# A change to a kernel

A Trainium2 kernel in raw Bass. Each change is traced through the code before it is run; then its result is given, and at the end why.

## The inputs

The reference program's inputs, by name, type and shape:

~~~text
x: float32 [16, 128, 256]
ctx_512: float32 [16, 128, 128]
itok_BxS2xS_0_7: int32 [16, 128, 128]
L0_attn_W_Q: float32 [16, 256, 64]
L0_attn_b_Q: float32 [16, 64]
L0_attn_W_K: float32 [16, 256, 64]
L0_attn_b_K: float32 [16, 64]
L0_attn_W_V: float32 [16, 256, 64]
L0_attn_b_V: float32 [16, 64]
L0_attn_W_O: float32 [16, 64, 256]
L0_attn_b_O: float32 [256]
L0_xattn_proj_in: float32 [8, 512, 256]
L0_xattn_proj_out: float32 [8, 256, 512]
L0_ffn_router_w: float32 [256, 16]
L0_ffn_wg_r: float32 [16, 256, 64]
L0_ffn_wu_r: float32 [16, 256, 64]
L0_ffn_wd_r: float32 [16, 64, 256]
L0_ffn_wg_s: float32 [2, 256, 128]
L0_ffn_wu_s: float32 [2, 256, 128]
L0_ffn_wd_s: float32 [2, 128, 256]
L1_attn_Wqkv: float32 [256, 768]
L1_attn_Wproj: float32 [256, 256]
L1_attn_bproj: float32 [256]
L1_xattn_Wq: float32 [256, 256]
L1_xattn_bq: float32 [256]
L1_xattn_Wk: float32 [128, 256]
L1_xattn_bk: float32 [256]
L1_xattn_Wv: float32 [128, 256]
L1_xattn_bv: float32 [256]
L1_xattn_Wo: float32 [256, 256]
L1_xattn_bo: float32 [256]
L1_ffn_gate_w: float32 [8, 256]
L1_ffn_gate_b: float32 [8]
L1_ffn_rms_w: float32 [8]
L1_ffn_w1: float32 [8, 256, 512]
L1_ffn_b1: float32 [8, 512]
L1_ffn_w2: float32 [8, 512, 256]
L1_ffn_b2: float32 [8, 256]
~~~

## The kernel

This version passes the check below. Parts that the changes do not touch are left out, as marked.

~~~python
import concourse.bass as bass
from concourse import mybir
DT = mybir.dt
F32, F32R, BF16, I32 = DT.float32, DT.float32r, DT.bfloat16, DT.int32
ACT = mybir.ActivationFunctionType
ALU = mybir.AluOpType
AX = mybir.AxisListType
P = 128
B, S, D = 16, 128, 256
DC = D // P
GB = 4
NG = B // GB
GT = GB * S
H = 16
QH = 4
NQ = GB * H // QH
E_OUT, E_HID = 8, 512
HC = E_HID // P
R_N, R_MID, SH_HID = 16, 64, 256
FC = (SH_HID + R_N * R_MID) // P
SC = SH_HID // P
LN_EPS = 1e-5
NEG = -float(2 ** 30)
C1 = 1
RAW = 1024
class Region:
    def __init__(self, nc, start, size):
        self.nc, self.start, self.at, self.end = nc, start, start, start + size
    def place(self, name, shape, dt):
        size = 1
        for n in shape[1:]:
            size *= n
        size = (size * (2 if dt == BF16 else 4) + 31) // 32 * 32
        t = self.nc.alloc_sbuf_tensor_at(name, shape, dt, offset=self.at)
        self.at += size
        assert self.at <= self.end, (name, self.at - self.start)
        return t
# ... lines 38 to 41 left out
class Attn:
    def __init__(self, tag, stage, hd, scale, mask, cross):
        self.tag, self.stage, self.hd, self.scale, self.mask, self.cross = tag, stage, hd, scale, mask, cross
        self.width = H * hd
        self.nch = self.width // P
        self.hpc = P // hd
        self.copies = self.hpc // 2
        self.vh = max(1, self.width // GT)
        self.vn = self.width // self.vh
        self.nz = (self.nch + 3) // 4
        self.zc = self.nch // self.nz
        self.fg = DC + 2 * self.nch + GB * self.vh
        self.qk = DC + 2 * self.nch
        self.fe = GB * (self.nz + 1)
        self.links = 2 * NQ + 2 * GB + (1 if cross else 0)
# ... lines 57 to 61 left out
    def of_quad(self, t, q):
        g, half = divmod(q, 2)
        if self.copies == 1:
            return t.rearrange("p (g i r e) -> p g r i e", g=2, i=QH, r=2)[:, g, half]
        return t.rearrange("p (g i e) -> p g i e", g=4, i=QH)[:, q]
def split3(nc, out, wh, wl, xh, xl, start, stop, **kw):
    nc.tensor.matmul(out, wh, xh, start=start, stop=False, **kw)
    nc.tensor.matmul(out, wh, xl, start=False, stop=False, **kw)
    return nc.tensor.matmul(out, wl, xh, start=False, stop=stop, **kw)
def program(nc, x_in, ctxT_in, itokT_in, w_a1, w_e1i, w_e1o, w_ffn, w_a4, w_a5, w_e6i, w_e6o,
# ... lines 72 to 81 left out
    X = keep.place("X", [P, B, D], F32)
    raw = [keep.place(f"raw{i}", [P, RAW], F32) for i in range(2)]
    ident = keep.place("ident", [P, P], F32)
# ... lines 85 to 89 left out
    gates = keep.place("gates", [P, B, E_OUT], F32)
    head8 = keep.place("head8", [P, 2, 4], F32)
    head = keep.place("head", [P, 4], F32)
    rw_h = keep.place("rw_h", [P, 48], F32R)
    rw_l = keep.place("rw_l", [P, 48], F32R)
    mx = keep.place("mx", [P, 2, QH], F32)
    negm = keep.place("negm", [P, 2, QH], F32)
    rec = keep.place("rec", [P, QH], F32)
    stats = keep.place("stats", [P, B, 6], F32)
    mv = keep.place("mv", [P, B, 2], F32)
    veps = keep.place("veps", [P, B], F32)
    rstd = keep.place("rstd", [P, B], F32)
    mhalf = keep.place("mhalf", [P, B], F32)
# ... lines 103 to 108 left out
    ps = nc.alloc_psum_tensor("ps", [P, 8, GT], F32)
# ... lines 110 to 116 left out
    wA5 = pair(r1c, "wA5", [P, 1536])
    slots6 = [pair(r1c, f"w6_{i}", [P, 2 * RAW]) for i in range(2)]
# ... lines 119 to 121 left out
    ctxg1 = r3a.place("ctxg1", [P, GB, S], F32)
    itokg = r3a.place("itokg", [P, GB, S], I32)
    junk = r3a.place("junk", [P, S], F32)
# ... lines 125 to 130 left out
    x_loaded = sem("x_loaded")
# ... lines 132 to 134 left out
    prep_done = sem("prep_done")
    chain = sem("chain")
    waited_sp = sem("waited_sp")
# ... lines 138 to 140 left out
    U_A1, U_E0 = 0, 8
    U_PAIR = 10
    U_A4 = U_PAIR + 6 * 4
    U_A5 = U_A4 + 4
    U_E6 = U_A5 + 2
    U_PAIR6 = U_E6 + 2
    def attn_setup(c):
        t = c.tag
        m = r2.again()
        c.Xs = m.place(t + "Xs", [P, GB, D], F32)
        c.XB = m.place(t + "XB", [P, GB, D], F32)
        c.XT = pair(m, t + "XT", [P, DC, GT])
        c.QT = m.place(t + "QT", [P, c.nch, GT], F32)
        c.KT = m.place(t + "KT", [P, c.nch, c.copies, GT], F32)
        c.V = m.place(t + "V", [P, GB, H, c.hd + 1], F32)
        c.Pr = m.place(t + "Pr", [P, 2, QH, S], F32)
        c.PT = m.place(t + "PT", [P, 2, QH, S], F32)
        c.z = m.place(t + "z", [P, 2, c.width], F32)
        c.zT = pair(m, t + "zT", [P, c.nch, S])
        c.r = m.place(t + "r", [P, 2, D], F32)
# ... lines 161 to 168 stand in the diff
    for c in (A1, A4, A5):
        attn_setup(c)
    def view(w, at, k, n):
        return [t[:, at:at + k * n].rearrange("p (k n) -> p k n", k=k) for t in w]
    A1.wq, A1.wk, A1.wv = (view(wA1, i * 2048, DC, 1024) for i in range(3))
    A1.wo = view(wA1, 3 * 2048, 8, D)
    qkv4 = view(wA4, 0, DC, 768)
    A4.wq, A4.wk, A4.wv = ([t[:, :, i * D:(i + 1) * D] for t in qkv4] for i in range(3))
    A4.wo = view(wA4, 1536, DC, D)
    A5.wq, A5.wk, A5.wv, A5.wo = view(wA5, 0, DC, D), view(wA5, 512, 1, D), view(wA5, 768, 1, D), view(wA5, 1024, DC, D)
# ... lines 179 to 233 stand in the diff
                                 start=True, stop=False)
            for i, (h, ch, half, j) in enumerate(c.heads(q)):
                rows64 = slice(64 * half, 64 * half + 64)
                last = nc.tensor.matmul(bank[:, i * S:(i + 1) * S], c.QT[rows64, ch, b * S:(b + 1) * S],
                                        c.KT[rows64, ch, j, b * S:(b + 1) * S],
# ... lines 239 to 262 stand in the diff
                    ch = f * c.zc + i
                    last = nc.tensor.transpose(bank[:, i * S:(i + 1) * S], c.z[:, b % 2, ch * P:(ch + 1) * P],
                                               ident[:, :])
                last.then_inc(c.s["e_full"], 1)
# ... lines 267 to 442 stand in the diff
        c = Stage()
        c.gelu, c.win, c.wout = gelu, win, wout
        c.first, c.pair0, c.per = first, pair0, per
        m = r2.again()
        c.XT = pair(m, tag + "XT", [P, DC, B * S])
        c.hT = pair(m, tag + "hT", [P, HC, GT])
# ... lines 449 to 458 left out
        c.steps = 14 + B if gelu else 0
# ... lines 460 to 464 left out
    def load_unit(sp, base, k, src, ncols):
        sp.wait_ge(prep_done, base + (k - 1))
        sp.dma_start(raw[k % 2][:, 0:ncols], src).then_inc(raw_loaded[k % 2], 16)
    def split_unit(v, base, k, w, ncols):
        v.wait_ge(raw_loaded[k % 2], (base + (k - k % 2)) * 8 + 16)
        nc.vector.tensor_scalar(w[0], raw[k % 2][:, 0:ncols], 1.0, None, ALU.mult).then_inc(split_hi, 1)
        v.wait_ge(split_hi, base + (k + 1))
        nc.vector.tensor_tensor(w[1], raw[k % 2][:, 0:ncols], w[0].bitcast(F32), ALU.subtract).then_inc(prep_done, 1)
    def cut(w, at, n):
        return [t[:, at:at + n] for t in w]
# ... lines 475 to 531 left out
    def mix_scalar(act, c):
# ... lines 533 to 539 left out
        with act.Fori(0, E_OUT // 2) as i:
            if c.gelu:
                act.wait_ge(c.s["b1_ready"], i + 1)
            for u in range(NU):
                e2, ch = u // (NG * HC), u % HC
                act.wait_ge(c.s["u_full"], i * NU + u + 1)
                if c.gelu:
                    bias = c.b1[:, e2, ch:ch + 1]
# ... lines 548 to 554 left out
            nc.gpsimd.tensor_tensor(c.t2[:, :], c.t1[:, :], mhalf[:, :], ALU.pow).then_inc(c.s["rstd_ready"], 1)
        pool.wait_ge(c.s["ln_var"], 1)
        nc.gpsimd.tensor_tensor(rstd[:, :], veps[:, :], mhalf[:, :], ALU.pow).then_inc(c.s["rstd_ready"], 1)
# ... lines 558 to 592 left out
        v.sem_inc(c.s["g_evac"], 2)
# ... lines 594 to 647 left out
        nc.vector.tensor_scalar(veps[:, :].unsqueeze(2), mv[:, :, 1:2], LN_EPS, None, ALU.add).then_inc(c.s["ln_var"], 1)
# ... lines 649 to 655 left out
    F3.Xs = m.place("f3Xs", [P, GB, D], F32)
    F3.XT = pair(m, "f3XT", [P, DC, GT])
# ... lines 658 to 675 left out
    F_LINKS = 18 + 2 * GB
# ... lines 677 to 690 left out
            nc.gpsimd.tensor_tensor(rstd[:, 0:GB], veps[:, 0:GB], mhalf[:, 0:GB], ALU.pow).then_inc(s["rstd_ready"], 1)
    def ffn_tensor(pe):
# ... lines 693 to 696 left out
        def g_fill(g, k):
            pe.wait_ge(s["g_evac"], g * FG + k + 1)
            return ps[:, 4 + k % 2, :]
# ... lines 700 to 708 left out
        def spread(g, c):
            bank = g_fill(g, DC + 2 + c - SC)
# ... lines 711 to 713 left out
            nc.tensor.matmul(bank, F3.sel[:, c - SC, :], F3.combT[1][:, :], start=False, stop=True).then_inc(s["g_full"], 1)
# ... lines 715 to 726 left out
        with pe.Fori(0, NG) as g:
            pe.wait_ge(s["xs_loaded"], (g + 1) * 16)
            for ch in range(DC):
                bank = g_fill(g, ch)
# ... lines 731 to 733 left out
            bank = g_fill(g, DC)
# ... lines 735 to 740 left out
            for c in range(FC + 2):
                if c < FC:
                    up(g, c)
                if c == SC - 1:
                    bank = g_fill(g, DC + 1)
# ... lines 746 to 753 left out
    def ffn_scalar(act):
        s = F3.s
        act.sem_inc(s["sg_ready"], 2)
        act.sem_inc(s["xt_hi"], C1)
        with act.Fori(0, NG) as g:
# ... lines 759 to 762 left out
            nc.scalar.activation(F3.pr[:, :, 0:R_N], F3.lg[:, :, :], ACT.Exp).then_inc(s["soft_exp"], 1)
            for c in range(FC + 1):
# ... lines 765 to 767 left out
                if c >= 1:
# ... lines 769 to 771 left out
                    else:
                        act.wait_ge(s["g_evac"], g * FG + DC + 2 + w - SC + 3)
                    nc.scalar.activation(F3.hT[0][:, w % 3, :], F3.h32[:, w % 2, :], ACT.Identity).then_inc(s["hi_ready"], 1)
    def ffn_vector(v, link):
        s = F3.s
        v.sem_inc(s["g_evac"], 2)
        v.sem_inc(s["t_done"], 2)
        v.sem_inc(s["r_done"], C1)
        v.sem_inc(s["h_ready"], C1)
# ... lines 781 to 784 left out
        for k in range(4):
            n, at = (768, k * 768) if k < 2 else (256, 1536 + (k - 2) * 256)
            split_unit(v, U_A4, k, cut(wA4, at, n), n)
# ... lines 788 to 794 stand in the diff
                                        ALU.subtract).then_inc(s["g_evac"], 1)
            v.wait_ge(s["g_full"], g * FG + DC + 1)
            lgp = ps[:, 4, 0:GB * R_N].rearrange("p (b e) -> p b e", b=GB)
            link(nc.vector.reduce_max(F3.t1[:, :], lgp, AX.X))
            nc.vector.tensor_tensor(F3.lg[:, :, :], lgp, over(F3.t1[:, :], R_N), ALU.subtract).then_inc(s["g_evac"], 1)
# ... lines 800 to 814 left out
            nc.vector.tensor_tensor(F3.comb[:, :, :], F3.comb[:, :, :], over(F3.t2[:, :], R_N), ALU.mult).then_inc(s["comb_ready"], 1)
            for c in range(FC + 1):
                if c < FC:
                    v.wait_ge(s["sg_ready"], g * FC + c + 3)
                    v.wait_ge(s["h_ready"], g * FC + max(c - 1, 0) + C1)
                    dst = F3.h32 if c < SC else F3.tt
# ... lines 821 to 825 left out
                        nc.vector.tensor_tensor(F3.h32[:, c % 2, :], F3.tt[:, c % 2, :], ps[:, 4 + k % 2, :], ALU.mult).then_inc(s["g_evac"], 1)
                        v.wait_ge(s["g_evac"], g * FG + k + 3)
                if c == SC - 1:
                    v.wait_ge(s["g_full"], g * FG + DC + 2)
                    src = ps[0:R_N, 4 + (DC + 1) % 2, :]
                    link(nc.vector.tensor_copy(F3.combT[0][:, :], src))
                    nc.vector.tensor_tensor(F3.combT[1][:, :], src, F3.combT[0][:, :].bitcast(F32), ALU.subtract).then_inc(s["g_evac"], 1)
                if c >= 1:
                    w = c - 1
                    v.wait_ge(s["hi_ready"], g * FC + w + 1)
                    nc.vector.tensor_tensor(F3.hT[1][:, w % 3, :], F3.h32[:, w % 2, :], F3.hT[0][:, w % 3, :].bitcast(F32),
                                            ALU.subtract).then_inc(s["h_ready"], 1)
            v.wait_ge(s["d_full"], g + 1)
            for j in range(GB):
                acc = ps[:, 6 + j // 2, (j % 2) * D:(j % 2 + 1) * D]
                nc.vector.tensor_tensor(F3.r[:, j, :], acc, X[:, g * GB + j, :], ALU.add).then_inc(s["r_done"], 1)
            v.wait_ge(s["r_done"], (g + 1) * GB + C1)
# ... lines 843 to 848 left out
            for j in range(GB):
                (link if j == GB - 1 else link.note)(nc.vector.bn_aggr(mv[:, j, :], stats[:, j, :]))
            nc.vector.tensor_scalar(veps[:, 0:GB].unsqueeze(2), mv[:, 0:GB, 1:2], LN_EPS, None, ALU.add).then_inc(s["ln_var"], 1)
            v.wait_ge(s["rstd_ready"], g + 1)
            for j in range(GB):
                nc.vector.tensor_scalar(X[:, g * GB + j, :], F3.r[:, j, :], mv[:, j, 0:1], rstd[:, j:j + 1],
                                        ALU.subtract, ALU.mult).then_inc(s["x_done"], 1)
            v.wait_ge(s["x_done"], (g + 1) * GB)
# ... lines 857 to 865 stand in the diff
        def __call__(self, ins, alone=False):
            self.note(ins)
# ... lines 868 to 876 stand in the diff
        def _(sp):
            sp.dma_start(X[:, :, :], x_in.rearrange("b s d -> s b d")).then_inc(x_loaded, 16)
            sp.dma_start(rows[:, :], rows_in.partition_broadcast(P)).then_inc(small_loaded, 16)
# ... lines 880 to 889 stand in the diff
            mix_sync(sp, M2)
            for k in range(4):
                n, at = (768, k * 768) if k < 2 else (256, 1536 + (k - 2) * 256)
                load_unit(sp, U_A4, k, w_a4[:, at:at + n], n)
            sp.wait_ge(stage_done, 2)
            ffn_sync(sp)
# ... lines 896 to 906 stand in the diff
            sp.dma_start(out.rearrange("b s d -> s b d"), X[:, :, :]).then_inc(out_stored, 16)
            sp.wait_ge(out_stored, 16)
        @block.gpsimd
        def _(pool):
            nc.gpsimd.memset(ident[:, :], 0.0).then_inc(consts_pool, 1)
# ... lines 912 to 917 left out
            nc.gpsimd.affine_select(out=causal[:, :, :], in_=causal[:, :, :], compare_op=ALU.is_ge, fill=NEG, base=0,
                                    pattern=[[0, QH], [-1, S]], channel_multiplier=1).then_inc(consts_pool, 1)
            nc.gpsimd.affine_select(out=band[:, :, :], in_=band[:, :, :], compare_op=ALU.is_ge, fill=NEG, base=8,
                                    pattern=[[0, QH], [-1, S]], channel_multiplier=1).then_inc(consts_pool, 1)
# ... lines 922 to 924 left out
            nc.gpsimd.affine_select(out=band[:, :, :], in_=band[:, :, :], compare_op=ALU.is_ge, fill=NEG, base=8,
                                    pattern=[[0, QH], [1, S]], channel_multiplier=-1).then_inc(consts_pool, 1)
# ... lines 927 to 963 left out
        def _(v):
            link = Link(v)
            nc.vector.memset(mhalf[:, :], -0.5).then_inc(consts_dve, 1)
            v.wait_ge(consts_pool, 10)
            nc.vector.tensor_copy(identb[:, :], ident[:, :]).then_inc(consts_dve, 1)
            nc.vector.tensor_tensor(head[:, :], head8[:, 0, :], head8[:, 1, :], ALU.add).then_inc(consts_dve, 1)
            v.wait_ge(small_loaded, 48)
# ... lines 971 to 991 stand in the diff
def kernel(**inputs):
    import numpy as np
    import concourse.bacc as bacc
# ... lines 995 to 1029 left out
    for name, v in x.items():
        v = np.ascontiguousarray(v)
        arrays[f"in_{name}"] = v
        args.append(nc.dram_tensor(f"in_{name}", v.shape, mb.dt.from_np(v.dtype), kind="ExternalInput").ap())
    args.append(nc.dram_tensor("out_0", (16, 128, 256), mb.dt.float32, kind="ExternalOutput").ap())
# ... lines 1035 to 1037 left out
~~~

## The check

Each version is built for the chip and then run in the instruction-level simulator with its race detector on. The run must end, and the outputs must be finite and agree with the reference within bounds. A version can fail by a data race, a semaphore race, a deadlock, NaN or inf, wrong values, a read of memory that it has not written, or a refusal by the build. The simulator fills memory that was never written with NaN and refuses most reads of bytes that still belong to an earlier tile.

## Change 1, to the kernel above

~~~diff
--- before.py
+++ after.py
@@ -161,8 +161,9 @@
         if c.cross:
             c.ctxg = m.place(t + "ctxg", [P, GT], F32)
             c.CT = pair(m, t + "CT", [P, GT])
+            c.bkm = m.place(t + "bkm", [P, c.nch, 4], F32)
         c.s = signals(t, "xs_loaded ctx_loaded xb_ready xt_hi ct_ready g_full g_evac s_full s_max p_ready pt_full "
-                      "pt_ready z_full z_ready e_full e_hi e_evac ln_var rstd_ready x_done gates_done")
+                      "pt_ready z_full z_ready e_full e_hi e_evac ln_var rstd_ready x_done gates_done k_half bk_ready")
     A1 = Attn("a1", 1, 64, 1 / 8.0, causal, False)
     A4 = Attn("a4", 4, 16, 1 / 4.0, band, False)
     A5 = Attn("a5", 5, 16, 1 / 4.0, None, True)
@@ -179,55 +180,120 @@
     A1.bq, A1.bk, A1.bv, A1.bo = col_bq1, col_bk1, bv1[:, :], row_bo1
     A4.bq, A4.bk, A4.bv, A4.bo = None, None, None, row_bo4
     A5.bq, A5.bk, A5.bv, A5.bo = col_bq5, col_bk5, row_bv5, row_bo5
-    A1.weights, A4.weights, A5.weights = U_E0, U_A5, U_E6
+    A1.needs = {("q", 0): U_A1 + 2, ("k", 0): U_A1 + 4, ("v", 0): U_A1 + 6, ("o", 0): U_A1 + 8}
+    A4.needs, A5.needs = {("q", 0): U_A5}, {("q", 0): U_E6}
+    def attn_order(c, first, last):
+        fills = [("q", ch, 0) for ch in range(c.nch)] + [("k", ch, 0) for ch in range(c.nch)]
+        fills += [("v", f, 0) for f in range(GB * c.vh)]
+        tail = [[("t", NQ - 1)], [("na", 2), ("pv", NQ - 2)], [("nb", 2), ("pv", NQ - 1)], [("zt", 3)], [],
+                [("o", 3)], [("na", 3)], [("nb", 3)]]
+        order = []
+        s0 = len(fills) - 1 - 2 * c.vh
+        for f in range(max(len(fills), len(tail))):
+            if not last:
+                order.append(fills[f])
+            if not first and f < len(tail):
+                order += [(kind, i, -1) for kind, i in tail[f]]
+            if not last and f in (s0, s0 + c.vh):
+                order.append(("s", (f - s0) // c.vh, 0))
+        if last:
+            return order
+        order.append(("t", 0, 0))
+        for n in range(2, NQ):
+            order.append(("s", n, 0))
+            if n >= 8 and n % 4 < 2:
+                order.append((("na", "nb")[n % 4], (n - 8) // 4, 0))
+            order += [("t", n - 1, 0), ("pv", n - 2, 0)]
+            if n >= 6 and n % 4 >= 2:
+                order.append((("zt", "o")[n % 4 - 2], (n - 6) // 4, 0))
+            if n == 8:
+                order.append(("x", 0, 0))
+        return order
+    def attn_groups(eng, c, steps):
+        steps(0, attn_order(c, True, False))
+        with eng.Fori(1, NG) as g:
+            steps(g, attn_order(c, False, False))
+        steps(NG, attn_order(c, False, True))
+    def attn_load_ctx(sp, g, to, done):
+        sp.dma_start(to, ctxT_in[:, bass.ds(g * GT, GT)]).then_inc(done, 16)
+    def attn_first_loads(sp, c):
+        sp.dma_start(c.Xs[:, :, :], X[:, 0:GB, :]).then_inc(c.s["xs_loaded"], 16)
+        if c.cross:
+            attn_load_ctx(sp, 0, c.ctxg[:, :], c.s["ctx_loaded"])
     def attn_sync(sp, c):
+        def settle():
+            sp.sem_inc(waited_sp, 1)
         with sp.Fori(0, NG) as g:
-            sp.wait_ge(c.s["xt_hi"], g * DC + C1)
-            sp.sem_inc(waited_sp, 1)
-            sp.wait_ge(c.s["xb_ready"], g + C1)
-            sp.sem_inc(waited_sp, 1)
-            sp.dma_start(c.Xs[:, :, :], X[:, bass.ds(g * GB, GB), :]).then_inc(c.s["xs_loaded"], 16)
-            if c.cross:
-                sp.wait_ge(c.s["ct_ready"], g + C1)
-                sp.sem_inc(waited_sp, 1)
-                sp.dma_start(c.ctxg[:, :], ctxT_in[:, bass.ds(g * GT, GT)]).then_inc(c.s["ctx_loaded"], 16)
             if c is A1:
                 sp.wait_ge(c.s["gates_done"], g * GB * E_OUT + C1)
-                sp.sem_inc(waited_sp, 1)
-                sp.dma_start(ctxg1[:, :, :].rearrange("p b s -> p (b s)"),
-                             ctxT_in[:, bass.ds(g * GT, GT)]).then_inc(c.s["ctx_loaded"], 16)
+                settle()
+                attn_load_ctx(sp, g, ctxg1[:, :, :].rearrange("p b s -> p (b s)"), c.s["ctx_loaded"])
                 sp.dma_start(itokg[:, :, :].rearrange("p b s -> p (b s)"),
                              itokT_in[:, bass.ds(g * GT, GT)]).then_inc(c.s["ctx_loaded"], 16)
+            nxt = (g + 1) % NG
+            sp.wait_ge(c.s["xt_hi"], g * DC + DC + C1)
+            settle()
+            sp.wait_ge(c.s["xb_ready"], g + 1 + C1)
+            settle()
+            sp.dma_start(c.Xs[:, :, :], X[:, bass.ds(nxt * GB, GB), :]).then_inc(c.s["xs_loaded"], 16)
+            if c.cross:
+                sp.wait_ge(c.s["ct_ready"], g + 1 + C1)
+                settle()
+                attn_load_ctx(sp, nxt, c.ctxg[:, :], c.s["ctx_loaded"])
     def attn_pool(pool, c):
         pool.sem_inc(c.s["xb_ready"], C1)
-        with pool.Fori(0, NG) as g:
-            pool.wait_ge(c.s["xs_loaded"], (g + 1) * 16)
-            pool.wait_ge(c.s["x_done"], g * GB + C1)
-            nc.gpsimd.tensor_tensor(c.XB[:, :, :], c.Xs[:, :, :],
-                                    c.bo.unsqueeze(1).broadcast_to([P, GB, D]), ALU.add).then_inc(c.s["xb_ready"], 1)
-            for b in range(GB):
-                pool.wait_ge(c.s["ln_var"], g * GB + b + 1)
-                nc.gpsimd.tensor_tensor(rstd[:, b:b + 1], veps[:, b:b + 1], mhalf[:, b:b + 1],
-                                        ALU.pow).then_inc(c.s["rstd_ready"], 1)
+        def steps(g, order):
+            for kind, b, back in order:
+                if kind == "na":
+                    pool.wait_ge(c.s["ln_var"], (g + back) * GB + b + 1)
+                    nc.gpsimd.tensor_tensor(rstd[:, b:b + 1], veps[:, b:b + 1], mhalf[:, b:b + 1],
+                                            ALU.pow).then_inc(c.s["rstd_ready"], 1)
+                if kind == "s" and b == 2:
+                    pool.wait_ge(c.s["xs_loaded"], g * 16 + 16)
+                    pool.wait_ge(c.s["x_done"], g * GB + C1)
+                    nc.gpsimd.tensor_tensor(c.XB[:, :, :], c.Xs[:, :, :],
+                                            c.bo.unsqueeze(1).broadcast_to([P, GB, D]), ALU.add).then_inc(c.s["xb_ready"], 1)
+        attn_groups(pool, c, steps)
+    PTB, ZB, G0, E0 = 2, 3, 4, 6
+    def filled(c, g, k):
+        return g * c.fg + (DC + k + 1)
+    def emptied(c, g, k):
+        return g * c.fg + (DC + k + 2)
     def attn_tensor(pe, c):
-        G0, E0, PTB, ZB = 4, 6, 2, 3
         def g_fill(g, k):
-            pe.wait_ge(c.s["g_evac"], g * c.fg + k + 1)
+            pe.wait_ge(c.s["g_evac"], emptied(c, g, k - 1))
             return ps[:, G0 + k % 2, :]
         def e_fill(g, k):
-            pe.wait_ge(c.s["e_evac"], g * c.fe + k + 1)
+            pe.wait_ge(c.s["e_evac"], g * c.fe + (k + 1))
             return ps[:, E0 + k % 2, :]
-        def project(g, k, w, ch, xh, xl, kc):
+        def transposed_x(g, n, k):
+            pe.wait_ge(c.s["xs_loaded"], n)
+            for ch in range(DC):
+                bank = g_fill(g, k + ch)
+                for j in range(GB):
+                    last = nc.tensor.transpose(bank[:, j * S:(j + 1) * S], c.Xs[:, j, ch * P:(ch + 1) * P], ident[:, :])
+                last.then_inc(c.s["g_full"], 1)
+        xh, xl = [c.XT[0][:, i, :] for i in range(DC)], [c.XT[1][:, i, :] for i in range(DC)]
+        kh, kl = ([c.CT[0][:, :]], [c.CT[1][:, :]]) if c.cross else (xh, xl)
+        def project(g, k, w, ch, xh, xl):
             bank = g_fill(g, k)
-            for i in range(kc):
+            for i in range(len(xh)):
                 last = split3(nc, bank, w[0][:, i, ch * P:(ch + 1) * P], w[1][:, i, ch * P:(ch + 1) * P],
-                              xh[i], xl[i], i == 0, i == kc - 1)
+                              xh[i], xl[i], i == 0, i == len(xh) - 1)
+            last.then_inc(c.s["g_full"], 1)
+        def project_v(g, f):
+            b, w = divmod(f, c.vh)
+            bank = g_fill(g, 2 * c.nch + f)
+            cols_v = slice(w * c.vn, (w + 1) * c.vn)
+            for i in range(len(kh)):
+                last = split3(nc, bank[:, 0:c.vn], kh[i][:, b * S:(b + 1) * S], kl[i][:, b * S:(b + 1) * S],
+                              c.wv[0][:, i, cols_v], c.wv[1][:, i, cols_v], i == 0, i == len(kh) - 1)
             last.then_inc(c.s["g_full"], 1)
         def scores(g, n):
             b, q = divmod(n, H // QH)
-            pe.wait_ge(c.s["p_ready"], g * NQ + n + 1)
+            pe.wait_ge(c.s["p_ready"], g * NQ + (n + 1))
             if n == 0:
-                pe.wait_ge(c.s["g_evac"], g * c.fg + c.qk + 2)
+                pe.wait_ge(c.s["g_evac"], emptied(c, g, 2 * c.nch))
             bank = ps[:, n % 2, :]
             if c.mask is not None:
                 nc.tensor.matmul(bank, identb[:, :], c.mask[:, :, :].rearrange("p a b -> p (a b)"),
@@ -239,24 +305,24 @@
                                         start=c.mask is None, stop=c.mask is None or i == QH - 1)
             last.then_inc(c.s["s_full"], 1)
         def transpose_p(g, n):
-            pe.wait_ge(c.s["p_ready"], g * NQ + n + 3)
-            pe.wait_ge(c.s["pt_ready"], g * NQ + n + C1)
+            pe.wait_ge(c.s["p_ready"], g * NQ + (n + 3))
+            pe.wait_ge(c.s["pt_ready"], g * NQ + (n + C1))
             for i in range(QH):
                 last = nc.tensor.transpose(ps[:, PTB, i * S:(i + 1) * S], c.Pr[:, n % 2, i, :], ident[:, :])
             last.then_inc(c.s["pt_full"], 1)
         def values(g, n):
             b, q = divmod(n, H // QH)
-            pe.wait_ge(c.s["pt_ready"], g * NQ + n + 1 + C1)
-            pe.wait_ge(c.s["z_ready"], g * NQ + n + C1)
-            if n == 0:
-                pe.wait_ge(c.s["g_evac"], (g + 1) * c.fg + 2)
+            pe.wait_ge(c.s["pt_ready"], g * NQ + (n + 1 + C1))
+            pe.wait_ge(c.s["z_ready"], g * NQ + (n + C1))
+            if q == 0:
+                pe.wait_ge(c.s["g_evac"], emptied(c, g, 2 * c.nch + (b + 1) * c.vh))
             w = c.hd + 1
             for i, (h, _, _, _) in enumerate(c.heads(q)):
                 last = nc.tensor.matmul(ps[:, ZB, i * w:(i + 1) * w], c.PT[:, n % 2, i, :],
                                         c.V[:, b, h, :], start=True, stop=True)
             last.then_inc(c.s["z_full"], 1)
         def transpose_z(g, b):
-            pe.wait_ge(c.s["z_ready"], g * NQ + (b + 1) * (H // QH) + C1)
+            pe.wait_ge(c.s["z_ready"], g * NQ + ((b + 1) * (H // QH) + C1))
             for f in range(c.nz):
                 bank = e_fill(g, b * (c.nz + 1) + f)
                 for i in range(c.zc):
@@ -267,176 +333,203 @@
         def out_project(g, b):
             k = b * (c.nz + 1) + c.nz
             bank = e_fill(g, k)
-            pe.wait_ge(c.s["e_evac"], g * c.fe + k + 2)
+            pe.wait_ge(c.s["e_evac"], g * c.fe + (k + 2))
             for ch in range(c.nch):
                 last = split3(nc, bank[:, 0:D], c.zT[0][:, ch, :], c.zT[1][:, ch, :],
                               c.wo[0][:, ch, :], c.wo[1][:, ch, :], ch == 0, ch == c.nch - 1)
             last.then_inc(c.s["e_full"], 1)
-        pe.wait_ge(prep_done, c.weights)
-        with pe.Fori(0, NG) as g:
-            pe.wait_ge(c.s["xs_loaded"], (g + 1) * 16)
-            for ch in range(DC):
-                bank = g_fill(g, ch)
-                for j in range(GB):
-                    last = nc.tensor.transpose(bank[:, j * S:(j + 1) * S], c.Xs[:, j, ch * P:(ch + 1) * P], ident[:, :])
-                last.then_inc(c.s["g_full"], 1)
-            pe.wait_ge(c.s["g_evac"], g * c.fg + DC + 2)
-            xh, xl = [c.XT[0][:, i, :] for i in range(DC)], [c.XT[1][:, i, :] for i in range(DC)]
-            if c.cross:
-                pe.wait_ge(c.s["ct_ready"], g + 1 + C1)
-                kh, kl = [c.CT[0][:, :]], [c.CT[1][:, :]]
-            else:
-                kh, kl = xh, xl
-            for ch in range(c.nch):
-                project(g, DC + ch, c.wq, ch, xh, xl, DC)
-            for ch in range(c.nch):
-                project(g, DC + c.nch + ch, c.wk, ch, kh, kl, len(kh))
-            for b in range(GB):
-                for v in range(c.vh):
-                    bank = g_fill(g, c.qk + b * c.vh + v)
-                    for i in range(len(kh)):
-                        cut = slice(v * c.vn, (v + 1) * c.vn)
-                        last = split3(nc, bank[:, 0:c.vn], kh[i][:, b * S:(b + 1) * S], kl[i][:, b * S:(b + 1) * S],
-                                      c.wv[0][:, i, cut], c.wv[1][:, i, cut], i == 0, i == len(kh) - 1)
-                    last.then_inc(c.s["g_full"], 1)
-            for n in range(NQ + 4):
-                if n < NQ:
-                    scores(g, n)
-                if 1 <= n <= NQ:
-                    transpose_p(g, n - 1)
-                if 2 <= n <= NQ + 1:
-                    values(g, n - 2)
-                if n % 4 == 2 and n >= 6:
-                    transpose_z(g, (n - 6) // 4)
-                if n % 4 == 3 and n >= 7:
-                    out_project(g, (n - 7) // 4)
+        def steps(g, order):
+            for kind, i, back in order:
+                if type(g) is int and g == 0 and (kind, i) in c.needs:
+                    pe.wait_ge(prep_done, c.needs[kind, i])
+                if kind == "q":
+                    if i == 0:
+                        pe.wait_ge(c.s["g_evac"], emptied(c, g, 0))
+                    project(g, i, c.wq, i, xh, xl)
+                elif kind == "k":
+                    if i == 0 and c.cross:
+                        pe.wait_ge(c.s["ct_ready"], g + 1 + C1)
+                    project(g, c.nch + i, c.wk, i, kh, kl)
+                elif kind == "v":
+                    project_v(g, i)
+                elif kind == "s":
+                    scores(g, i)
+                elif kind == "t":
+                    transpose_p(g + back, i)
+                elif kind == "pv":
+                    values(g + back, i)
+                elif kind == "zt":
+                    transpose_z(g + back, i)
+                elif kind == "o":
+                    out_project(g + back, i)
+                elif kind == "x":
+                    transposed_x(g, g * 16 + 32, c.fg - DC)
+        transposed_x(0, 16, -DC)
+        attn_groups(pe, c, steps)
     def attn_scalar(act, c):
         act.sem_inc(c.s["p_ready"], 2)
         act.sem_inc(c.s["xt_hi"], C1)
-        with act.Fori(0, NG) as g:
+        def transposed_x(g, k):
             for ch in range(DC):
-                act.wait_ge(c.s["g_full"], g * c.fg + ch + 1)
-                nc.scalar.activation(c.XT[0][:, ch, :], ps[:, 4 + ch % 2, :], ACT.Identity).then_inc(c.s["xt_hi"], 1)
-            for n in range(NQ + 4):
-                if n < NQ:
-                    act.wait_ge(c.s["s_max"], g * NQ + n + 1)
-                    for i in range(QH):
-                        last = nc.scalar.activation(c.Pr[:, n % 2, i, :], ps[:, n % 2, i * S:(i + 1) * S], ACT.Exp,
-                                                    bias=negm[:, n % 2, i:i + 1], scale=c.scale)
+                act.wait_ge(c.s["g_full"], filled(c, g, k + ch))
+                nc.scalar.activation(c.XT[0][:, ch, :], ps[:, G0 + ch % 2, :], ACT.Identity).then_inc(c.s["xt_hi"], 1)
+        def steps(g, order):
+            for kind, i, back in order:
+                if kind == "s":
+                    act.wait_ge(c.s["s_max"], g * NQ + (i + 1))
+                    for j in range(QH):
+                        last = nc.scalar.activation(c.Pr[:, i % 2, j, :], ps[:, i % 2, j * S:(j + 1) * S], ACT.Exp,
+                                                    bias=negm[:, i % 2, j:j + 1], scale=c.scale)
                     last.then_inc(c.s["p_ready"], 1)
-                if n % 4 == 2 and n >= 6:
-                    b = (n - 6) // 4
+                elif kind == "k" and c.copies > 1:
+                    k = c.nch + i
+                    act.wait_ge(c.s["g_full"], filled(c, g, k))
+                    for j in range(c.copies // 2):
+                        bias = 0.0 if c.bk is None else c.bkm[:, i, j:j + 1]
+                        last = nc.scalar.activation(c.KT[:, i, j, :], ps[:, G0 + k % 2, :], ACT.Identity,
+                                                    bias=bias, scale=head[:, j:j + 1])
+                    last.then_inc(c.s["k_half"], 1)
+                elif kind == "zt":
                     for f in range(c.nz):
-                        k = b * (c.nz + 1) + f
-                        act.wait_ge(c.s["e_full"], g * c.fe + k + 1)
+                        k = i * (c.nz + 1) + f
+                        act.wait_ge(c.s["e_full"], (g + back) * c.fe + (k + 1))
                         nc.scalar.activation(c.zT[0][:, f * c.zc:(f + 1) * c.zc, :].rearrange("p a b -> p (a b)"),
-                                             ps[:, 6 + k % 2, 0:c.zc * S], ACT.Identity).then_inc(c.s["e_hi"], 1)
-    def attn_vector(v, c, link):
+                                             ps[:, E0 + k % 2, 0:c.zc * S], ACT.Identity).then_inc(c.s["e_hi"], 1)
+                elif kind == "x":
+                    transposed_x(g, c.fg - DC)
+        if c.cross:
+            act.wait_ge(c.s["bk_ready"], 1)
+        transposed_x(0, -DC)
+        attn_groups(act, c, steps)
+    def attn_vector(v, c, link, extra):
         v.sem_inc(c.s["g_evac"], 2)
         v.sem_inc(c.s["e_evac"], 2)
-        for first in (c.s["ct_ready"], c.s["gates_done"], c.s["x_done"], c.s["pt_ready"], c.s["z_ready"]):
-            v.sem_inc(first, C1)
+        for first in ("ct_ready", "gates_done", "x_done", "pt_ready", "z_ready"):
+            v.sem_inc(c.s[first], C1)
         nc.vector.memset(c.V[:, :, :, c.hd:c.hd + 1], 1.0)
+        if c.cross:
+            nc.vector.tensor_tensor(c.bkm[:, :, :], c.bk.unsqueeze(2).broadcast_to([P, c.nch, 4]),
+                                    head[:, :].unsqueeze(1).broadcast_to([P, c.nch, 4]), ALU.mult).then_inc(c.s["bk_ready"], 1)
         def lo(hi, low, psum, done):
             nc.vector.tensor_tensor(low, psum, hi.bitcast(F32), ALU.subtract).then_inc(done, 1)
+        def transposed_x(g, n):
+            for ch in range(DC):
+                v.wait_ge(c.s["xt_hi"], n * DC + (ch + 1 + C1 - DC))
+                lo(c.XT[0][:, ch, :], c.XT[1][:, ch, :], ps[:, G0 + ch % 2, :], c.s["g_evac"])
+            if c.cross:
+                v.wait_ge(c.s["ctx_loaded"], n * 16)
+                link(nc.vector.tensor_copy(c.CT[0][:, :], c.ctxg[:, :]))
+                nc.vector.tensor_tensor(c.CT[1][:, :], c.ctxg[:, :], c.CT[0][:, :].bitcast(F32),
+                                        ALU.subtract).then_inc(c.s["ct_ready"], 1)
+        def query(g, ch):
+            v.wait_ge(c.s["g_full"], filled(c, g, ch))
+            if c.bq is None:
+                last = nc.vector.tensor_copy(c.QT[:, ch, :], ps[:, G0 + ch % 2, :])
+            else:
+                last = nc.vector.tensor_scalar(c.QT[:, ch, :], ps[:, G0 + ch % 2, :], c.bq[:, ch:ch + 1], None, ALU.add)
+            last.then_inc(c.s["g_evac"], 1)
+        def key(g, ch):
+            k = c.nch + ch
+            src = ps[:, G0 + k % 2, :]
+            v.wait_ge(c.s["g_full"], filled(c, g, k))
+            if c.copies == 1:
+                last = nc.vector.tensor_scalar(c.KT[:, ch, 0, :], src, c.bk[:, ch:ch + 1], None, ALU.add)
+            else:
+                for j in range(c.copies // 2, c.copies):
+                    if j == c.copies - 1:
+                        v.wait_ge(c.s["k_half"], g * c.nch + (ch + 1))
+                    if c.bk is None:
+                        last = nc.vector.tensor_scalar(c.KT[:, ch, j, :], src, head[:, j:j + 1], None, ALU.mult)
+                    else:
+                        last = nc.vector.tensor_scalar(c.KT[:, ch, j, :], src, c.bk[:, ch:ch + 1],
+                                                       head[:, j:j + 1], ALU.add, ALU.mult)
+            last.then_inc(c.s["g_evac"], 1)
+        def value(g, f):
+            b, w = divmod(f, c.vh)
+            k = 2 * c.nch + f
+            hv = c.vn // c.hd
+            v.wait_ge(c.s["g_full"], filled(c, g, k))
+            dst = c.V[:, b, w * hv:(w + 1) * hv, 0:c.hd]
+            src = ps[:, G0 + k % 2, 0:c.vn].rearrange("p (h e) -> p h e", h=hv)
+            if c.bv is None:
+                last = nc.vector.tensor_copy(dst, src)
+            else:
+                bias = c.bv[:, w * c.vn:(w + 1) * c.vn].rearrange("p (h e) -> p h e", h=hv)
+                last = nc.vector.tensor_tensor(dst, src, bias, ALU.add)
+            last.then_inc(c.s["g_evac"], 1)
+        def maxima(g, n):
+            v.wait_ge(c.s["s_full"], g * NQ + (n + 1))
+            link(nc.vector.reduce_max(mx[:, n % 2, :], ps[:, n % 2, :].rearrange("p (h k) -> p h k", h=QH), AX.X))
+            nc.vector.tensor_scalar(negm[:, n % 2, :], mx[:, n % 2, :], -c.scale, None, ALU.mult).then_inc(c.s["s_max"], 1)
+        def gates_of(g, n):
+            b = n // 4
+            if n == 0:
+                v.wait_ge(c.s["ctx_loaded"], g * 32 + 32)
+            for e in range(2 * (n % 4), 2 * (n % 4) + 2):
+                nc.vector.scalar_tensor_tensor(junk[:, :], itokg[:, b, :], float(e), ctxg1[:, b, :], ALU.is_equal,
+                                               ALU.mult, accum_out=gates[:, g * GB + b, e:e + 1]).then_inc(c.s["gates_done"], 1)
+                v.wait_ge(c.s["gates_done"], g * (GB * E_OUT) + (b * E_OUT + e + 1 + C1))
+        def head_outputs(g, n):
+            q = n % (H // QH)
+            w = c.hd + 1
+            zz = ps[:, ZB, 0:QH * w].rearrange("p (h e) -> p h e", h=QH)
+            v.wait_ge(c.s["z_full"], g * NQ + (n + 1))
+            link(nc.vector.reciprocal(rec[:, :].unsqueeze(2), zz[:, :, c.hd:w]))
+            nc.vector.tensor_tensor(c.of_quad(c.z[:, n // 4 % 2, :], q), zz[:, :, 0:c.hd],
+                                    rec[:, :].unsqueeze(2).broadcast_to([P, QH, c.hd]), ALU.mult).then_inc(c.s["z_ready"], 1)
         def norm_a(g, b):
             k = b * (c.nz + 1) + c.nz
-            v.wait_ge(c.s["e_full"], g * c.fe + k + 1)
+            v.wait_ge(c.s["e_full"], g * c.fe + (k + 1))
             if b == 0:
                 v.wait_ge(c.s["xb_ready"], g + 1 + C1)
-            nc.vector.tensor_tensor(c.r[:, b % 2, :], ps[:, 6 + k % 2, 0:D], c.XB[:, b, :], ALU.add).then_inc(c.s["e_evac"], 1)
-            v.wait_ge(c.s["e_evac"], g * c.fe + k + 3)
+            nc.vector.tensor_tensor(c.r[:, b % 2, :], ps[:, E0 + k % 2, 0:D], c.XB[:, b, :], ALU.add).then_inc(c.s["e_evac"], 1)
+            v.wait_ge(c.s["e_evac"], g * c.fe + (k + 3))
             link(nc.vector.bn_stats(stats[:, b, :], c.r[:, b % 2, :]), alone=True)
             link(nc.vector.bn_aggr(mv[:, b, :], stats[:, b, :]))
             nc.vector.tensor_scalar(veps[:, b:b + 1], mv[:, b, 1:2], LN_EPS, None, ALU.add).then_inc(c.s["ln_var"], 1)
         def norm_b(g, b):
-            v.wait_ge(c.s["rstd_ready"], g * GB + b + 1)
+            v.wait_ge(c.s["rstd_ready"], g * GB + (b + 1))
             nc.vector.tensor_scalar(X[:, g * GB + b, :], c.r[:, b % 2, :], mv[:, b, 0:1], rstd[:, b:b + 1],
                                     ALU.subtract, ALU.mult).then_inc(c.s["x_done"], 1)
-            v.wait_ge(c.s["x_done"], g * GB + b + 1 + C1)
-        with v.Fori(0, NG) as g:
-            link.begin(g, c.links)
-            for ch in range(DC):
-                v.wait_ge(c.s["xt_hi"], g * DC + ch + 1 + C1)
-                lo(c.XT[0][:, ch, :], c.XT[1][:, ch, :], ps[:, 4 + ch % 2, :], c.s["g_evac"])
-            if c.cross:
-                v.wait_ge(c.s["ctx_loaded"], (g + 1) * 16)
-                link(nc.vector.tensor_copy(c.CT[0][:, :], c.ctxg[:, :]))
-                nc.vector.tensor_tensor(c.CT[1][:, :], c.ctxg[:, :], c.CT[0][:, :].bitcast(F32),
-                                        ALU.subtract).then_inc(c.s["ct_ready"], 1)
-            for ch in range(c.nch):
-                k = DC + ch
-                v.wait_ge(c.s["g_full"], g * c.fg + k + 1)
-                if c.bq is None:
-                    last = nc.vector.tensor_copy(c.QT[:, ch, :], ps[:, 4 + k % 2, :])
-                else:
-                    last = nc.vector.tensor_scalar(c.QT[:, ch, :], ps[:, 4 + k % 2, :], c.bq[:, ch:ch + 1], None, ALU.add)
-                last.then_inc(c.s["g_evac"], 1)
-            for ch in range(c.nch):
-                k = DC + c.nch + ch
-                v.wait_ge(c.s["g_full"], g * c.fg + k + 1)
-                for j in range(c.copies):
-                    if c.copies == 1:
-                        last = nc.vector.tensor_scalar(c.KT[:, ch, j, :], ps[:, 4 + k % 2, :], c.bk[:, ch:ch + 1], None, ALU.add)
-                    elif c.bk is None:
-                        last = nc.vector.tensor_scalar(c.KT[:, ch, j, :], ps[:, 4 + k % 2, :], head[:, j:j + 1], None, ALU.mult)
-                    else:
-                        last = nc.vector.tensor_scalar(c.KT[:, ch, j, :], ps[:, 4 + k % 2, :], c.bk[:, ch:ch + 1],
-                                                       head[:, j:j + 1], ALU.add, ALU.mult)
-                last.then_inc(c.s["g_evac"], 1)
-            hv = c.vn // c.hd
-            for b in range(GB):
-                for w in range(c.vh):
-                    k = c.qk + b * c.vh + w
-                    v.wait_ge(c.s["g_full"], g * c.fg + k + 1)
-                    dst = c.V[:, b, w * hv:(w + 1) * hv, 0:c.hd]
-                    src = ps[:, 4 + k % 2, 0:c.vn].rearrange("p (h e) -> p h e", h=hv)
-                    if c.bv is None:
-                        last = nc.vector.tensor_copy(dst, src)
-                    else:
-                        bias = c.bv[:, w * c.vn:(w + 1) * c.vn].rearrange("p (h e) -> p h e", h=hv)
-                        last = nc.vector.tensor_tensor(dst, src, bias, ALU.add)
-                    last.then_inc(c.s["g_evac"], 1)
-            if c is A1:
-                v.wait_ge(c.s["ctx_loaded"], (g + 1) * 32)
-            for n in range(NQ + 6):
-                if n < NQ:
-                    v.wait_ge(c.s["s_full"], g * NQ + n + 1)
-                    link(nc.vector.reduce_max(mx[:, n % 2, :], ps[:, n % 2, :].rearrange("p (h k) -> p h k", h=QH), AX.X))
-                    nc.vector.tensor_scalar(negm[:, n % 2, :], mx[:, n % 2, :], -c.scale, None, ALU.mult).then_inc(c.s["s_max"], 1)
-                if n % 4 == 0 and n >= 8:
-                    norm_a(g, (n - 8) // 4)
-                if n % 4 == 1 and n >= 9:
-                    norm_b(g, (n - 9) // 4)
-                if 1 <= n <= NQ:
-                    m = n - 1
-                    v.wait_ge(c.s["pt_full"], g * NQ + m + 1)
-                    nc.vector.tensor_copy(c.PT[:, m % 2, :, :].rearrange("p a b -> p (a b)"), ps[:, 2, :]).then_inc(c.s["pt_ready"], 1)
-                if 2 <= n <= NQ + 1:
-                    m = n - 2
-                    b, q = divmod(m, H // QH)
-                    w = c.hd + 1
-                    zz = ps[:, 3, 0:QH * w].rearrange("p (h e) -> p h e", h=QH)
-                    v.wait_ge(c.s["z_full"], g * NQ + m + 1)
-                    link(nc.vector.reciprocal(rec[:, :].unsqueeze(2), zz[:, :, c.hd:w]))
-                    dst = c.of_quad(c.z[:, b % 2, :], q)
-                    nc.vector.tensor_tensor(dst, zz[:, :, 0:c.hd], rec[:, :].unsqueeze(2).broadcast_to([P, QH, c.hd]),
-                                            ALU.mult).then_inc(c.s["z_ready"], 1)
-                if n % 4 == 2 and n >= 6:
-                    b = (n - 6) // 4
+            v.wait_ge(c.s["x_done"], g * GB + (b + 1 + C1))
+        def steps(g, order):
+            if type(g) is not int:
+                link.begin(g, 1, c.links)
+            for kind, i, back in order:
+                if kind == "q":
+                    query(g, i)
+                elif kind == "k":
+                    key(g, i)
+                elif kind == "v":
+                    value(g, i)
+                elif kind == "s":
+                    maxima(g, i)
+                    if c is A1:
+                        gates_of(g, i)
+                elif kind == "t":
+                    v.wait_ge(c.s["pt_full"], (g + back) * NQ + (i + 1))
+                    nc.vector.tensor_copy(c.PT[:, i % 2, :, :].rearrange("p a b -> p (a b)"), ps[:, PTB, :]).then_inc(c.s["pt_ready"], 1)
+                elif kind == "pv":
+                    head_outputs(g + back, i)
+                elif kind == "zt":
                     for f in range(c.nz):
-                        k = b * (c.nz + 1) + f
-                        v.wait_ge(c.s["e_hi"], g * GB * c.nz + b * c.nz + f + 1)
-                        lo(c.zT[0][:, f * c.zc:(f + 1) * c.zc, :].rearrange("p a b -> p (a b)"),
-                           c.zT[1][:, f * c.zc:(f + 1) * c.zc, :].rearrange("p a b -> p (a b)"),
-                           ps[:, 6 + k % 2, 0:c.zc * S], c.s["e_evac"])
-                if c is A1 and n < NQ:
-                    b = n // 4
-                    for e in range(2 * (n % 4), 2 * (n % 4) + 2):
-                        nc.vector.scalar_tensor_tensor(junk[:, :], itokg[:, b, :], float(e), ctxg1[:, b, :], ALU.is_equal,
-                                                       ALU.mult, accum_out=gates[:, g * GB + b, e:e + 1]).then_inc(c.s["gates_done"], 1)
-                        v.wait_ge(c.s["gates_done"], g * GB * E_OUT + b * E_OUT + e + 1 + C1)
-        link.end(NG)
+                        k = i * (c.nz + 1) + f
+                        v.wait_ge(c.s["e_hi"], (g + back) * (GB * c.nz) + (i * c.nz + f + 1))
+                        part = slice(f * c.zc, (f + 1) * c.zc)
+                        lo(c.zT[0][:, part, :].rearrange("p a b -> p (a b)"), c.zT[1][:, part, :].rearrange("p a b -> p (a b)"),
+                           ps[:, E0 + k % 2, 0:c.zc * S], c.s["e_evac"])
+                elif kind == "na":
+                    norm_a(g + back, i)
+                elif kind == "nb":
+                    norm_b(g + back, i)
+                elif kind == "x":
+                    transposed_x(g, g + 2)
+                if type(g) is int and g == 0 and (kind, i) in extra:
+                    extra[kind, i]()
+            if type(g) is not int:
+                link.end(NG)
+        transposed_x(0, 1)
+        attn_groups(v, c, steps)
     NU = 2 * NG * HC
     NG_STEPS = 8
     def mix_setup(tag, gelu, win, wout, first, pair0, per):
@@ -788,7 +881,7 @@
         def over(t, n):
             return t.unsqueeze(2).broadcast_to([P, GB, n])
         with v.Fori(0, NG) as g:
-            link.begin(g, F_LINKS)
+            link.begin(g, 0, F_LINKS)
             for ch in range(DC):
                 v.wait_ge(s["xt_hi"], g * DC + ch + 1 + C1)
                 nc.vector.tensor_tensor(F3.XT[1][:, ch, :], ps[:, 4 + ch % 2, :], F3.XT[0][:, ch, :].bitcast(F32),
@@ -857,9 +950,10 @@
         link.end(NG)
     class Link:
         def __init__(self, v):
-            self.v, self.total = v, 0
-        def begin(self, g, per):
+            self.v, self.total, self.g, self.per, self.k = v, 0, 0, 0, 0
+        def begin(self, g, first, per):
             self.g, self.per, self.k = g, per, 0
+            self.total -= first * per
         def note(self, ins):
             self.k += 1
             ins.then_inc(chain, 1)
@@ -868,9 +962,10 @@
             self.v.wait_ge(chain, self.g * self.per + (self.total + self.k))
             if alone:
                 self.v.sem_inc(waited, 1)
-        def end(self, times):
+        def end(self, beyond):
             assert self.k == self.per, (self.k, self.per)
-            self.total += self.per * times
+            self.total += self.per * beyond
+            self.g, self.per, self.k = 0, 0, 0
     block = nc.Block()
     with block as block:
         @block.sync
@@ -880,10 +975,12 @@
             sp.dma_start(cols[:, :], cols_in).then_inc(small_loaded, 16)
             sp.dma_start(bv1[:, :], bv_in.partition_broadcast(P)).then_inc(small_loaded, 16)
             for k in range(8):
+                if k == 2:
+                    sp.wait_ge(x_loaded, 16)
+                    attn_first_loads(sp, A1)
                 if k >= 2:
                     sp.wait_ge(prep_done, k - 1)
                 sp.dma_start(raw[k % 2][:, :], w_a1[:, k * RAW:(k + 1) * RAW]).then_inc(raw_loaded[k % 2], 16)
-            sp.wait_ge(x_loaded, 16)
             attn_sync(sp, A1)
             load_unit(sp, U_E0, 0, w_e1i[0], RAW)
             load_unit(sp, U_E0, 1, w_e1o[0], RAW)
@@ -896,11 +993,13 @@
             for k in range(2):
                 load_unit(sp, U_A5, k, w_a5[:, k * 768:(k + 1) * 768], 768)
             sp.wait_ge(stage_done, 3)
+            attn_first_loads(sp, A4)
             attn_sync(sp, A4)
             load_unit(sp, U_E6, 0, w_e6i[0], RAW)
             load_unit(sp, U_E6, 1, w_e6o[0], RAW)
             sp.wait_ge(stage_done, 4)
             sp.dma_start(b2rows[:, :, :].rearrange("p e d -> p (e d)"), b2_in.partition_broadcast(P)).then_inc(b2_loaded, 16)
+            attn_first_loads(sp, A5)
             attn_sync(sp, A5)
             mix_sync(sp, M6)
             sp.wait_ge(stage_done, 6)
@@ -971,21 +1070,25 @@
             nc.vector.tensor_copy(rw_h[:, :], col_rw).then_inc(consts_dve, 1)
             v.wait_ge(consts_dve, 4)
             nc.vector.tensor_tensor(rw_l[:, :], col_rw, rw_h[:, :].bitcast(F32), ALU.subtract).then_inc(consts_dve, 1)
-            for k in range(8):
+            def split_a1(k):
                 split_unit(v, U_A1, k, cut(wA1, k * RAW, RAW), RAW)
-            attn_vector(v, A1, link)
+            def split_a5(k):
+                split_unit(v, U_A5, k, cut(wA5, k * 768, 768), 768)
+            def split_e6(k):
+                split_unit(v, U_E6, k, cut(slots6[0], k * RAW, RAW), RAW)
+            split_a1(0)
+            split_a1(1)
+            attn_vector(v, A1, link, {("q", 0): lambda: split_a1(2), ("q", 2): lambda: split_a1(3),
+                                      ("q", 4): lambda: split_a1(4), ("q", 6): lambda: split_a1(5),
+                                      ("k", 0): lambda: split_a1(6), ("k", 2): lambda: split_a1(7)})
             v.sem_inc(stage_done, 1)
             mix_vector(v, M2)
             v.sem_inc(stage_done, 1)
             ffn_vector(v, link)
             v.sem_inc(stage_done, 1)
-            for k in range(2):
-                split_unit(v, U_A5, k, cut(wA5, k * 768, 768), 768)
-            attn_vector(v, A4, link)
+            attn_vector(v, A4, link, {("pv", 2): lambda: split_a5(0), ("pv", 6): lambda: split_a5(1)})
             v.sem_inc(stage_done, 1)
-            for k in range(2):
-                split_unit(v, U_E6, k, cut(slots6[0], k * RAW, RAW), RAW)
-            attn_vector(v, A5, link)
+            attn_vector(v, A5, link, {("pv", 2): lambda: split_e6(0), ("pv", 6): lambda: split_e6(1)})
             v.sem_inc(stage_done, 1)
             mix_vector(v, M6)
             v.sem_inc(stage_done, 1)
~~~

### Trace

1. Hunks in order.
 - `attn_setup`: adds `bkm` in region r2 for the cross stage, and semaphores `k_half`, `bk_ready`.
 - Attention: `needs` replaces `weights`; `attn_order` lists (kind, index, back); `attn_groups` emits a prologue with g=0, a `Fori(1, NG)` body and an epilogue with g=NG. `attn_sync` loads the next group's `Xs`. Pool computes `rstd` and `XB` by order entry.
 - `attn_tensor`: fills renumbered through `filled`/`emptied`, with the next group's x transposes at `("x",0)`; banks 2 to 7 as before.
 - `attn_scalar`: takes half of the key copies into `KT`. `attn_vector`: follows the order, with `extra` weight splits in it.
 - `ffn_vector`: `link.begin(g, 0, F_LINKS)`.
 - `Link`: new `g`, `per`, `k` state, `begin(g, first, per)`, `end(beyond)`; touches `chain`.
 - Sync block: `attn_first_loads` before each attention stage. Vector block: splits moved into `extra`.

2. Constants. A1: nch=8, copies=1, vh=2, nz=2, fg=2+16+8=26, fe=12, links=32+8=40. A4: nch=2, copies=4, vh=1, fg=10, fe=8, links=40. A5: the same as A4 with one more link, 41.

3. Does every step appear once over the groups? The prologue emits s 0 to 15, t 0 to 14, pv 0 to 13, na 0 and 1. The tail emits t15, pv14, pv15, na2, na3. One body has 16 s links, 2+14 pv links and 4 na of two links each: 40, and `x` adds one for cross. `assert self.k == self.per` holds.

4. Is the fill counter right? `g_evac` starts at 2. The first x fill uses k=-2, so `emptied(c,0,-3)` is 1; the second needs 2; both pass. For its bank, fill q0 needs 3, which is one evacuation. At g=1 in A1, q0's bank needs 26+3=29: the prologue has 2+24+2=28 fills, so 27 evacuations plus 2 is 29, meaning the fill two before it is empty. Bank parity holds because 26 and 10 are even. This closes.

5. Does next-group loading deadlock? In iteration g=0, sync waits `xt_hi >= 3` (initial 1, two from the prologue x transposes) and `xb_ready >= 2`. Pool produces that at s2, with `x_done >= 1`, which the vector queue seeds. PE needs `xs_loaded >= 32` at `x`, after s8, so no cycle. At g=3, `nxt` is 0 and the load makes 80, which `transposed_x(3, 80, ...)` awaits. The A1 gate loads wait `gates_done` 1, 33, 65, 97, the first met by the vector queue's seed and each later one by the earlier group. Closed.

6. Do early weights arrive? A1 splits 0 and 1 precede the stage; q0 needs prep 2. k0 needs 4, from splits at q0 and q2. v0 needs 6, from q4 and q6. o0 needs 8, from k0 and k2. Each split is emitted ahead of its consumer on the vector queue, and sync issues loads before `attn_sync`. Closed.

7. Are `QT`, `KT`, `V`, `Pr` overwritten too early? In a body the vector engine writes `QT` only after `g_full` of the new q0, behind s15 on PE. The Trainium skill's TensorE page says matmuls complete in program order, so s15 has finished. In A4, pv15 stands at f=2 and v0 at f=4, so `V` is safe too. `XB` is rewritten at s2 after `x_done >= 4g+1`, all earlier norms. Closed.

8. Now `Link`. Its wait is `self.v.wait_ge(chain, self.g * self.per + (self.total + self.k))`. In the A1 prologue g=per=0 and total=0, so waits are 1, 2, and so on, up to 16 (s) + 14 (pv) + 4 (na0, na1) = 34. Each equals the count including its own instruction. Correct.

9. The body calls `link.begin(g, 1, c.links)`: `self.g, self.per, self.k = g, per, 0` and `self.total -= first * per`. Is the prologue's 34 folded into total first? No: k becomes 0 and total becomes 0-40=-40. At g=1 the wait is 40-40+k, that is 1 to 40. But `chain` already stands at 34, so values 35 to 74 were needed.

10. Follow the first one, at g=1. The tail entry f=1 holds pv14: `link(nc.vector.reciprocal(rec...))` raises `chain` from 34 to 35, and its wait is `chain >= 1`, already true. The next vector instruction is the `tensor_tensor` that reads `rec`. No wait separates the two: `z_full` was awaited before the reciprocal. The Trainium skill states for VectorE that a same-engine read-after-write with no semaphore is not safe in spite of the DRAIN, and that a small statistic can be read stale. So the `rec` write and read are unordered.

11. Does a later line repair it? The same shortage of 34 holds for `mx` to `negm`, `stats` to `mv`, and `mv` to `veps`. At g=2 waits start at 41 while the needed start is 75; the shortage does not shrink. `end(NG)` makes total -40+160=120; epilogue waits are 121 to 126 against 155 to 160. That epilogue's k of 6 is also dropped by the next `begin`, so the FFN runs 40 short as well. All of `Link` is printed, and nothing else adds k to total.

12. Could a low wait be a semaphore race instead? `chain` is incremented only through `note`, on the vector engine, and each wait is merely satisfied too early. The consequence is an unprotected data access.

13. Remaining place: `key` for copies=4. The scalar engine reads `ps[:, G0 + k % 2, :]` for j=0,1 while the vector engine reads the same bank for j=2; the `k_half` wait stands only before j=3. The Trainium skill's PSUM page says ScalarE and VectorE reads of one bank and quadrant collide, reads against reads included. This is a second fault, possible in A4 and later in time. `KT` columns are disjoint, and the `k_half` wait covers the scalar reads before `g_evac`.

14. `bkm` is written by the vector engine from `c.bk` and `head`, both loaded or built much earlier; ACT waits `bk_ready >= 1` before use. Closed.

15. Weighing. The prologue of A1 runs correctly; the first body trip then has a certain unordered write and read of `rec`, on every schedule, because `chain >= 1` is met long before. The forecast is a data race, with the A4 bank overlap of the same kind behind it. Stale values could follow, but the race detector should meet the unordered access first.

Verdict before the run: it fails with a data race (chance of passing: 3 in 100).

### Result

The version failed with a data race.

~~~text
RaceCondition: Single-core race (core 0)
READ(stats_66) without proper synchronization with prior op WRITE(stats_66) which is DVE instruction #178, but this READ is only synchronized with DVE instructions through #177.
Prior Instruction I-7553 : DVE BNStats wait:S[a1_e_evac]>=R[DVE_tmp_7550] out=[dt.float32@stats_66_set+12:[[96, 128], [1, 6]]] in=[dt.float32@a1r_102_set:[[512, 128], [1, 256]]]  update:S[chain]++1
Current Instruction I-7560 : DVE BNStatsAggregate out=[dt.float32@mv_67_set+4:[[32, 128], [1, 2]]] in=[dt.float32@stats_66_set+12:[[96, 128], [1, 6]]]  update:S[chain]++1
~~~

## Trying a fix

Steps 9 and 11 found it. `stats` +12 and `mv` +4 are b=2: the tail's `na` 2, ahead of step 10's `pv` 14. #178 raises `chain` to 35, while its wait asks for 1. `begin` must fold in the `self.k` left by prologue or epilogue; one place serves every caller.

~~~diff
--- before.py
+++ after.py
@@ -953,6 +953,6 @@
             self.v, self.total, self.g, self.per, self.k = v, 0, 0, 0, 0
         def begin(self, g, first, per):
+            self.total += self.k - first * per
             self.g, self.per, self.k = g, per, 0
-            self.total -= first * per
         def note(self, ins):
             self.k += 1
~~~

In A1 the body now starts at total 34-40=-6, so its waits are 35 to 154. `end(NG)` gives 154, the epilogue waits 155 to 160, and the FFN begins from 160. A5 carries 36 from its prologue in the same way. No wait exceeds the increments before it, so no deadlock comes in. Step 13's shared bank reads in `key` remain and may show next, as may an ordering fault in left-out lines; passing is likelier than not. Chance of passing: 76 in 100.

The patched version failed with a data race.

~~~text
PsumBankConflict: PSUM bank conflict (core 0): Activation READ(ps) and the earlier DVE READ(ps) both use PSUM bank 4, partitions 0-31, and nothing orders them: the earlier instruction is DVE instruction #1341 and engine Activation is only synchronized with DVE instructions through #1339. Two engines may not access one 2048-byte PSUM bank within the same 32-partition quadrant at the same time, reads included and whether or not their bytes overlap (here partitions 0-127 on DVE and 0-127 on Activation): the bank is one single-ported RAM per partition and the hardware does not arbitrate. On trn2 the NEFF runs to completion and NRT reports TRAINIUM_NC_ERROR_TYPE_PSUM_COLLISION (NRT_EXEC_COMPLETED_WITH_ERR, code 1004), a colliding read can return corrupted data and a colliding Activation or DVE write is mostly dropped; measured for every pairing of a PE write, an Activation read or write and a DVE read or write in one block, clean across quadrants and across banks. Order the two with a semaphore wait, or put them on different banks. (neuron-cc's scheduler fences such pairs, in a pass conco
~~~

### A second try, on top of the first

The first fault is gone, and the one it hid now shows, that of step 13. The message, cut at its end, names a DVE read of bank 4, #1341, and an Activation read ordered only behind #1339. In A4 `key` has `copies` 4 and `nch` 2, so key fill `k` = 2 lies in bank `G0` + 0 = 4. Counted from the code, #1339 would be the evacuation of q0, which frees the bank for that fill; #1340 that of q1; #1341 the copy `j` = 2. Both engines wait only for `g_full`, and the `k_half` wait stands before `j` = 3. The repair must put every vector read behind the scalar ones, so the wait belongs before `j` = `c.copies // 2`. That also mends bank 5 and A5 and keeps the sharing of copies.

~~~diff
--- before.py
+++ after.py
@@ -437,5 +437,5 @@
             else:
                 for j in range(c.copies // 2, c.copies):
-                    if j == c.copies - 1:
+                    if j == c.copies // 2:
                         v.wait_ge(c.s["k_half"], g * c.nch + (ch + 1))
                     if c.bk is None:
~~~

The scalar engine finishes copies 0 and 1 and raises `k_half`; then the vector engine reads for copies 2 and 3, and its `g_evac` frees the bank. The count stays `g * c.nch + (ch + 1)`. Scalar and vector meet the `k` entries in one order and the scalar needs only `g_full` there, so no cycle arises. In the attention stages the other shared banks are handed over by `xt_hi`, `e_hi` and `s_max`. What remains is a later fault in A4, A5 or left-out lines. Chance of passing: 86 in 100.

The patched version passed the check.

The run confirms that both patches together clear the check; it does not test either alone on the whole kernel, and the patched version was not run on a chip. They cure both faults and keep the change, giving up only the overlap of copy `j` = 2 with the scalar copies. "The repair must put every vector read behind the scalar ones" is too strong: the opposite order or different banks would also do.

## Why change 1 failed

Two rules decide. On the vector engine a read after a write needs a semaphore wait that covers the write, directly or through another engine, or an explicit drain: the Trainium skill's VectorE page says the DRAIN does not make it safe. Before the change the printed links stood in loops closed by `end`, so none went uncounted.

For the second fault, the skill's PSUM page lets no two engines use one bank and quadrant at once, reads included. Before the change the vector engine alone made all key copies.

On a chip, a stale `stats` read and, in A4 and A5, a collision with wrong key copies are likely; not run.

The trace in hindsight. The forecast was right. Steps 8 and 9 decided it, with 34 links dropped.

Step 10 is false in "`link(nc.vector.reciprocal(rec...))` raises `chain` from 34 to 35": the entry is `[("na", 2), ("pv", NQ - 2)]`, so `bn_stats` raises it to 35, and the reciprocal is link 3, reaching 37 and waiting for 3. Step 15 repeats the count in "because `chain >= 1` is met long before". The `rec` pair is unordered too, but the first pair is `stats`, which step 11 lists only as a further case.

Step 13 holds: the run after the first patch stopped at that overlap in bank 4, and the patched version waits for `k_half` before the first vector read.

To carry over. When a loop's first trip is peeled into straight-line code, recount the running total behind each semaphore wait at the loop's first trip, adding every increment the peeled part made before its counter is reset. When work on one PSUM bank and quadrant is split over two engines, make the first access of the engine that goes second wait for the last access of the other, reads included, or use different banks.
